# Ternary gated-scan layer followed by modulated attention and MLP layers

A Trainium2 kernel in raw Bass, and a series of changes to it. Each change is traced through the code, then its result is given.

Each engine runs its own program, and semaphores order the programs. A first layer with ternary weights and a gated scan feeds the sequence `SEQ`, which holds two attention layers (the second causal) and four MLPs over two batches. In attention, float32 queries and keys are split into three bf16 pieces by the scalar and vector engines and stacked by DMA into `QZ` and `KZ`; row maxima of eight units (two batches by four head groups) are found, each before its unit's scores, with 16 steps per unit without the causal mask and 11 with it. `schedule` fixes one item order that the tensor and vector engines share through a ring of three PSUM banks: `slots[0]` runs before the 64 score steps and `slots[s + 1]` after step `s`. A "parts" item turns a unit's negated maxima into `nmp`, and the sync engine copies them into rows `MROW` to `MROW + 2` of `QZ` before that unit's scores.

## The inputs

The reference program's inputs, by name, type and shape:

~~~text
x: float32 [2, 512, 128]
cond_1024: float32 [2, 128]
mask_BxS_bk0: bool [2, 512]
L0_cond_wi: float32 [128, 128]
L0_cond_ni: float32 [128]
L0_cond_wf: float32 [128, 128]
L0_cond_nf: float32 [128]
L0_cond_wg: float32 [128, 128]
L0_cond_ng: float32 [128]
L0_cond_wo: float32 [128, 128]
L0_cond_no_: float32 [128]
L0_cond_gn: float32 [128]
L0_cond_wm1: float32 [1024, 128]
L0_cond_nm1: float32 [128]
L0_cond_wm2: float32 [128, 512]
L0_cond_nm2: float32 [512]
L0_cond_wa0: float32 [128, 128]
L0_cond_na0: float32 [128]
L0_cond_wa1: float32 [1152, 128]
L0_cond_na1: float32 [128]
L0_cond_wa2: float32 [128, 576]
L0_cond_na2: float32 [576]
L0_cond_wa3: float32 [768, 128]
L0_cond_ba3: float32 [768]
L0_cond_na3: float32 [128]
L0_cond_wr: float32 [768]
L0_cond_wa4: float32 [768, 768]
L0_cond_ba4: float32 [768]
L0_cond_na4: float32 [768]
L1_cond_w_qkv: float32 [128, 384]
L1_cond_w_proj: float32 [128, 128]
L1_cond_b_proj: float32 [128]
L1_cond_w_fc1: float32 [128, 512]
L1_cond_b_fc1: float32 [512]
L1_cond_w_fc2: float32 [512, 128]
L1_cond_b_fc2: float32 [128]
L1_cond_w_ada: float32 [128, 768]
L1_cond_b_ada: float32 [768]
L2_cond_ada_w: float32 [128, 384]
L2_cond_ada_b: float32 [384]
L2_cond_ssm_w1: float32 [128, 128]
L2_cond_ssm_b1: float32 [128]
L2_cond_ssm_w2: float32 [128, 128]
L2_cond_ssm_b2: float32 [128]
L2_cond_bwd_w1: float32 [128, 128]
L2_cond_bwd_b1: float32 [128]
L2_cond_bwd_w2: float32 [128, 128]
L2_cond_bwd_b2: float32 [128]
L2_cond_ffada_w: float32 [128, 384]
L2_cond_ffada_b: float32 [384]
L2_cond_ff_w1: float32 [128, 256]
L2_cond_ff_b1: float32 [256]
L2_cond_ff_w2: float32 [256, 128]
L2_cond_ff_b2: float32 [128]
L3_cond_Wqkv: float32 [128, 384]
L3_cond_Wproj: float32 [128, 128]
L3_cond_bproj: float32 [128]
L3_cond_W1: float32 [128, 512]
L3_cond_b1: float32 [512]
L3_cond_W2: float32 [512, 128]
L3_cond_b2: float32 [128]
L3_cond_g1: float32 [128]
L3_cond_be1: float32 [128]
L3_cond_g2: float32 [128]
L3_cond_be2: float32 [128]
L3_cond_Wada: float32 [128, 768]
L3_cond_bada: float32 [768]
~~~

## The kernel

This version passes the check below. Parts that the changes do not touch are left out, as marked.

~~~python
import concourse.bass as bass
from concourse import mybir
from contextlib import ExitStack
F32, BF16, U8 = mybir.dt.float32, mybir.dt.bfloat16, mybir.dt.uint8
ACT = mybir.ActivationFunctionType
ALU = mybir.AluOpType
AX = mybir.AxisListType
B, S, D = 2, 512, 128
TB = S // 128
NH, HD = 16, D // 16
HG = 4
ADA = 576
ADC = 5
OUT6 = 6 * D
MAGIC = 12582912.0
SCALE = float(HD) ** -0.5
NEG = -1.0e30
PIECES = (0, 0, 0, 1, 1, 2)
PIECES_K = (0, 1, 2, 0, 1, 0)
KROWS = HD * len(PIECES)
MROW = 96
WA_N = (D, 2 * ADA, ADC * D, OUT6, 6 * OUT6)
WA_AT = (0, D, D + 2 * ADA, D + 2 * ADA + ADC * D, D + 2 * ADA + ADC * D + OUT6)
# ... lines 24 to 28 left out
ROWA = {"na0": 0, "na1": 128, "na2": 256, "na3": 832, "ba3": 960, "wr": 1728, "ba4": 2496, "na4": 3264}
ROWA_N = 4032
ATT_W = {"ada": 0, "qkv": 768, "proj": 1152, "fc1": 1280, "fc2": 1792}
ATT_WN = 2304
L2_W = {"ada": 0, "w1": 768, "w2": 1024, "f1": 1280, "f2": 1536}
L2_WN = 1792
COL = {"ada1": 0, "ada2": 4, "ada3": 8, "b1_1": 12, "b1_2a": 16, "b1_2f": 18, "b1_3": 20, "g1": 24, "be1": 25, "g2": 26, "be2": 27, "c": 28}
COL_N = 30
ROWG_N = 13 * D
def build(nc, x_in, out, wa_in, w0_in, w1_in, w2_in, w3_in, row0_in, rowa_in, rowg_in, col_in, mask_in, c_in, ident_in,
          cmask_in, inv_in, sel_in, fill_in):
    with ExitStack() as ctx:
        def sb(name, shape, dt=F32):
            return ctx.enter_context(nc.sbuf_tensor(name, shape, dt))
        sems = {}
        def sem(name):
            if name not in sems:
                sems[name] = ctx.enter_context(nc.semaphore(name))
            return sems[name]
# ... lines 48 to 51 left out
        QZ = big[:, 0:NH * B * S].rearrange("p (b h t) -> p h b t", h=NH, b=B)
        KZ = big[:, NH * B * S:].rearrange("p (b h t) -> p h b t", h=NH, b=B)
# ... lines 54 to 80 left out
        PS = [ctx.enter_context(nc.psum_tensor(f"ps{i}", [128, 512], F32)) for i in range(2)]
        E = [ctx.enter_context(nc.psum_tensor(f"pe{i}", [128, 2, 512], F32)) for i in range(2)]
        PS += [E[0][:, 0, :], E[0][:, 1, :], E[1][:, 0, :], E[1][:, 1, :]]
        PS += [ctx.enter_context(nc.psum_tensor(f"ps{i}", [128, 512], F32)) for i in range(6, 8)]
# ... lines 85 to 116 left out
        def gated_w(n, b, c):
            w, at = WG0[n] if b == 0 else (wg1, WG1_AT[n])
            return w[:, at + c * D:at + (c + 1) * D]
        def gate_bias(n, b):
            return gbc[:, n // 2, b, n % 2]
        spl = tern[:, 0:6 * B * S].rearrange("p (k i b t) -> p k i b t", k=2, i=3, b=B)
        resid = tern[:, 6 * B * S:6 * B * S + 4 * S].bitcast(F32).rearrange("p (k t) -> p k t", k=2)
        V = [scr[:, 4096 + 2048 * b:6144 + 2048 * b].rearrange("p (t h e) -> p t h e", t=TB, h=NH) for b in range(B)]
        P = scr[:, 0:2 * HG * S].rearrange("p (i h t) -> p i h t", i=2, h=HG)
# ... lines 126 to 128 left out
        nmr = sb("nmr", [128, 16])
        nmp = sb("nmp", [48, 2, 128], BF16)
        oT = scr[:, 8192:9216].rearrange("p (k t) -> p k t", k=2)
        rec = sb("rec", [128, 2, TB, HG])
        o_tok = xn[:, :, :].rearrange("p t (h e) -> p t h e", h=NH)
        onesrow = cmask[0:3, 0, :]
# ... lines 135 to 137 left out
            def link(ins):
                count[0] += 1
                ins.then_inc(sem(name), 1)
                eng.wait_ge(sem(name), count[0])
            return link
        def tiles(b):
            return range(TB * b, TB * b + TB)
        def bt(b):
            return slice(TB * b, TB * b + TB)
        def wide(ap, n=TB):
            return ap.rearrange("p (o k) -> p o k", o=1).broadcast_to([128, n, ap.shape[1]])
        def per_token(ap, k=D):
            return ap.rearrange("p (t o) -> p t o", o=1).broadcast_to([128, ap.shape[1], k])
        def bank3(i):
            return bank[i].rearrange("p (t d) -> p t d", d=D)
        PARTS = ([(4, wa_f, WA_AT[4] + i * 1152, 1152, WA_AT[4] + i * 1152) for i in range(4)]
                 + [(5 + j, w0_f, W0_AT[j], W0_N[j], NWA + W0_AT[j]) for j in range(6)])
        LAYERS = {1: (w1, ATT_W), 2: (w2, L2_W), 3: (w3, ATT_W)}
        NORMS = [(1, 0, 1e-5), (1, 2, 1e-5), (2, 0, 1e-6), (2, 2, 1e-6), (3, 0, 1e-5), (3, 2, 1e-5)]
        MLPS = {1: dict(w=w1, at=ATT_W["fc1"], n=4, bias=COL["b1_1"], func=ACT.Gelu),
                2: dict(w=w2, at=L2_W["w1"], n=2, bias=COL["b1_2a"], func=ACT.Gelu),
                3: dict(w=w2, at=L2_W["f1"], n=2, bias=COL["b1_2f"], func=ACT.Gelu_apprx_tanh),
                5: dict(w=w3, at=ATT_W["fc1"], n=4, bias=COL["b1_3"], func=ACT.Gelu)}
        SEQ = ((0, "att", 1), (1, "mlp", 1), (2, "mlp", 2), (3, "mlp", 3), (4, "att", 3), (5, "mlp", 5))
        def max_steps(causal):
            steps = []
            for qt in range(TB):
                w = 128 * (qt + 1) if causal else S
                hb = max(1, 512 // w) if causal else 1
                hb = 2 if hb == 3 else min(hb, HG)
                for h in range(0, HG, hb):
                    steps.append((qt, list(range(h, min(h + hb, HG))), w))
            return steps
        START = {3: "turn", 6: "qkv", 9: "q_high", 10: "k_high", 11: "low"}
        OUTSIDE = ("turn", "qkv", "q_high", "k_high", "low", "norm")
        LAG = 2
        EARLY = {38: "o_turn", 40: "proj", 42: "norm", 44: "n_turn"}
        MODULATED = 46
        TURNS = [(n, b) for n, _, _ in SEQ for b in range(B) if b or n not in (1, 5)]
        MLP_NO = {n: i for i, n in enumerate(MLPS)}
        TURN_BANK, QK_BANKS, V_BANKS = 4, (2, 3, 6, 2), (5, 3)
        RING = (0, 1, 7)
        def schedule(n):
            maxima = [("max", u, i) for u in range(8) for i in range(n)]
            at, slots = 0, [[]]
            def advance(to):
                nonlocal at
                while at < min(to, len(maxima)):
                    if at in START:
                        slots[-1].append((START[at], 1))
                    slots[-1].append(maxima[at])
                    at += 1
                    if at > n and at % n == LAG:
                        slots[-1].append(("parts", at // n - 1))
            ahead = n + n // 2 + 2
            first = n + 6
            advance(min(first, ahead))
            last = 8 * (len(maxima) - ahead) // n
            for s in range(64):
                slots.append([])
                advance(min(ahead + ((s + 1) * n + 7) // 8, first + (s + 1) * n // 5))
                if s == last + 1:
                    slots[-1].append(("parts", 7))
                if s >= 8 and s % 8 == 5:
                    slots[-1].append(("out", s // 8 - 1))
                if s in EARLY:
                    slots[-1].append((EARLY[s], 0))
            slots.append([("out", 7), ("o_turn", 1), ("proj", 1), ("norm", 1)])
            return slots
        def ring_place(n_max, item):
            ring_items = [x for slot in schedule(n_max) for x in slot if x[0] not in OUTSIDE]
            return ring_items.index(item)
        @block.sync
        def _(sp):
            def load(dst, src, name):
                sp.dma_start(dst, src).then_inc(sem(name), 16)
            load(crow[:], c_in, "ld_cond")
            load(rowa, rowa_in, "ld_cond")
            load(col[:], col_in, "ld_col")
            load(inv[:], inv_in, "ld_const")
            load(sel[:], sel_in, "ld_const")
            load(ident[:], ident_in, "ld_const")
            load(cmask[:], cmask_in, "ld_const")
# ... lines 221 to 229 left out
            load(maskb[:], mask_in, "ld_w123")
            sp.wait_ge(sem("tern"), len(PARTS))
            sp.wait_ge(sem("params_rows"), 1)
            q_and_k = NH * B * S
            for at in (0, q_and_k):
                load(big[KROWS:MROW, at:at + q_and_k], fill_in[0:1, :].broadcast_to([MROW - KROWS, NH * B * S]), "filled")
            load(big[MROW:MROW + 3, q_and_k:], fill_in[1:2, :].broadcast_to([3, NH * B * S]), "filled")
            for a, (layer, causal) in enumerate(((1, False), (3, True))):
                def stack(b, i0, i1):
                    for i in range(i0, i1):
                        qk, j = i // len(PIECES), i % len(PIECES)
                        if j == 0:
                            sp.wait_ge(sem(f"a{a}_split"), 2 * b + qk + 1)
                        dst, piece = ((QZ, PIECES[j]), (KZ, PIECES_K[j]))[qk]
                        sp.dma_start(dst[HD * j:HD * j + HD, :, b, :],
                                     spl[:, qk, piece, b, :]).then_inc(sem(f"a{a}_stack{b}"), 16)
                n_dma = 2 * len(PIECES)
                stack(0, 0, n_dma)
                for u in range(2 * TB):
                    if 1 <= u <= 3:
                        stack(1, (u - 1) * n_dma // 3, u * n_dma // 3)
                    b, g = u // 4, u % 4
                    sp.wait_ge(sem(f"a{a}_nmp"), u + 1)
                    sp.dma_start(QZ[MROW:MROW + 3, HG * g:HG * g + HG, b, :], nmp[:, u % 2]).then_inc(sem(f"a{a}_mrow{u % 2}"), 16)
            for b in range(B):
                sp.wait_ge(sem("x_done"), b + 1)
                sp.dma_start(out[b].rearrange("(t p) d -> p t d", p=128), x_tok[:, bt(b)]).then_inc(sem("stored"), 16)
            sp.wait_ge(sem("stored"), 16 * B)
        @block.gpsimd
        def _(pool):
            link = chained(pool, "pool_chain")
            def inv_root(dst, src, wait, count, done, n):
                pool.wait_ge(sem(wait), count)
                nc.gpsimd.tensor_tensor(dst, src, half[0:src.shape[0], 0:n], ALU.pow).then_inc(sem(done), 1)
            link(nc.gpsimd.memset(half[:], -0.5))
            nc.gpsimd.memset(ones[:], 1.0).then_inc(sem("ones"), 1)
            for k in range(6):
                if k in (2, 4):
                    b = k // 2 - 1
                    inv_root(rstd[:, bt(b)], var[:, bt(b)], "ln_a", b + 1, "ln_a_root", TB)
                inv_root(cst[:, 2:3], cst[:, 1:2], "c_ms", k + 1, "c_root", 1)
            def root(stage, b):
                inv_root(rstd[:, bt(b)], var[:, bt(b)], stage, b + 1, stage + "_root", TB)
            for b in range(B):
                root("ms_a", b)
            pool.wait_ge(sem("ld_w123"), 16 * 5)
# ... lines 276 to 317 left out
            def n_root(n, b):
                inv_root(rstd[:, bt(b)], var[:, bt(b)], "n_var", B * n + b + 1, "n_root", TB)
            for n, kind, layer in SEQ:
# ... lines 321 to 331 left out
                if kind == "att":
                    a = 0 if layer == 1 else 1
                    n_max = len(max_steps(layer == 3))
                    for u in range(8):
# ... lines 336 to 343 left out
                        if u == 5:
                            n_root(n + 1, 0)
                        elif u == 6:
                            add_bias(n + 1, 0)
                if n == 2:
# ... lines 349 to 351 left out
        def _(dve):
            v = nc.vector
            link = chained(dve, "dve_chain")
            def ternary(j, w, at, n, to):
                for lo in range(0, n, 1152):
                    m = min(1152, n - lo)
                    src, dst = w[:, at + lo:at + lo + m], tern[:, to + lo:to + lo + m]
                    v.tensor_scalar(dst, src, wsc[:, j:j + 1], 0.5, ALU.mult, ALU.is_gt)
# ... lines 360 to 397 left out
            def norm_stats(b, eps, done):
                for t in tiles(b):
                    last = v.bn_stats(st6[:, t], x_tok[:, t])
                link(last)
                for t in tiles(b):
                    last = v.bn_aggr(mv[:, t], st6[:, t])
                link(last)
                v.tensor_scalar(var[:, bt(b)], mv[:, bt(b), 1], eps, None, ALU.add).then_inc(sem(done), 1)
            def normed(b, wait, count):
                dve.wait_ge(sem(wait), count)
                for t in tiles(b):
                    last = v.tensor_scalar(xn[:, t], x_tok[:, t], mv[:, t, 0:1], rstd[:, t:t + 1],
                                           ALU.subtract, ALU.mult)
                return last
            dve.wait_ge(sem("ld_cond"), 32)
            def row(name, n):
                return rowa[:, ROWA[name]:ROWA[name] + n]
# ... lines 415 to 444 left out
            def tern_wa(j, lo=0, n=None):
                return lambda: ternary(j, wa_f, WA_AT[j] + lo, n or WA_N[j], WA_AT[j] + lo)
            def nothing():
                pass
            def stats_x(b):
                def f():
                    if b == 0:
                        dve.wait_ge(sem("ld_x"), 16)
                    norm_stats(b, 1e-6, "ln_a")
                return f
            def normed_x(b):
                return lambda: link(normed(b, "ln_a_root", b + 1))
            def clip(i0, i1):
                def f():
                    for i in range(i0, i1):
                        _, w, at, n, _ = PARTS[i]
                        dve.wait_ge(sem("rounded"), i + 1)
                        v.tensor_scalar(w[:, at:at + n], w[:, at:at + n], MAGIC + 1.0, MAGIC - 1.0, ALU.min,
                                        ALU.max).then_inc(sem("clipped"), 1)
                return f
            def main_scales():
                dve.wait_ge(sem("ld_w0"), 16)
                weight_scales(2, 4, 11)
                dve.sem_inc(sem("wscales"), 1)
# ... lines 469 to 510 left out
            def mean_square(b, wait, src, n, eps, done):
                dve.wait_ge(sem(wait), b + 1)
                v.tensor_scalar(var[:, bt(b)], src, 1.0 / n, eps, ALU.mult, ALU.add).then_inc(sem(done), 1)
# ... lines 514 to 527 left out
            def amax(b, m, src):
                return v.tensor_reduce(q4[:, 0, m, bt(b)], src, AX.X, ALU.max, apply_absolute_value=True)
            def ints(b, m, wait, count, bk, done):
                dve.wait_ge(sem(wait), count)
                v.tensor_scalar(qT[:, m, b], bank[bk], MAGIC, None, ALU.subtract).then_inc(sem(done), 1)
# ... lines 533 to 541 left out
            def a_product(b, m):
                name = ("ni", "nf", "ng")[m]
                link(v.tensor_tensor(vq[m][:, bt(b)], mx[:, bt(b)], wide(row0[:, ROW0[name]:ROW0[name] + D]), ALU.mult))
                link(amax(b, m, vq[m][:, bt(b)]))
            def a_factors(b):
                dve.wait_ge(sem("ms_a_root"), b + 1)
                factors(b, slice(0, 3), slice(WI, WI + 3), rstd[:, bt(b)], "fac_a")
            def a_ints(b, m):
                ints(b, m, "qm_aT", 3 * b + m + 1, 4 * b + (0, 2, 0)[m], "qT_a")
            def a_dequantised(b):
                dve.wait_ge(sem("y_a"), b + 1)
                for m, bk in enumerate((1, 3, 2)):
                    last = v.tensor_tensor(vq[m][:, bt(b)], bank3(4 * b + bk), per_token(q4[:, 4, m, bt(b)]), ALU.mult)
                last.then_inc(sem("yd_a"), 1)
            def scan_input(b):
                dve.wait_ge(sem("sig_a"), b + 1)
                link(v.tensor_tensor(vq[0][:, bt(b)], vq[0][:, bt(b)], sg[0][:, bt(b)], ALU.mult))
                v.tensor_tensor(vq[0][:, bt(b)], vq[0][:, bt(b)], sg[1][:, bt(b)], ALU.mult).then_inc(sem("iv"), 1)
            def scan(b):
                dve.wait_ge(sem("fT"), b + 1)
                v.tensor_tensor_scan(oT[:, b], hT[:, b], bank[4 * b], 0.0, ALU.mult, ALU.add).then_inc(sem("scan"), 1)
            def gated_scan(b):
                dve.wait_ge(sem("o_tok"), b + 1)
                dve.wait_ge(sem("gg"), b + 1)
                v.tensor_tensor(vq[0][:, bt(b)], bank3(4 * b + 3), vq[2][:, bt(b)], ALU.mult).then_inc(sem("u_a"), 1)
            def o_product(b):
                dve.wait_ge(sem("u_a"), b + 1)
                link(v.tensor_tensor(vq[1][:, bt(b)], vq[0][:, bt(b)], wide(row0[:, ROW0["no"]:ROW0["no"] + D]), ALU.mult))
                amax(b, 0, vq[1][:, bt(b)])
# ... lines 571 to 578 left out
            def o_factors(b):
                s = bt(b)
                dve.wait_ge(sem("ms_u_root"), b + 1)
                link(v.tensor_tensor(rr[:, 1, s], rr[:, 1, s], rstd[:, s], ALU.mult))
                factors(b, 0, WO, rr[:, 1, s], "fac_o")
            def o_residual(b):
                link(gated_add(b, 0, "y_o", 4 * b + 1, 2 * D))
                norm_stats(b, 1e-6, "ln_b")
            def b_product(b):
                dve.wait_ge(sem("mx_b"), b + 1)
                link(v.tensor_tensor(xn[:, bt(b)], mx[:, bt(b)], wide(row0[:, ROW0["nm1"]:ROW0["nm1"] + D]), ALU.mult))
                link(amax(b, 0, xn[:, bt(b)]))
            def b_factors(b):
                dve.wait_ge(sem("ms_b_root"), b + 1)
                factors(b, 0, WM1, rstd[:, bt(b)], "fac_b")
            def hidden(t):
                dve.wait_ge(sem("h_sig"), t + 1)
                v.tensor_tensor(hu[:, t], bank[3 + 2 * (t % 2)], hv[:, t], ALU.mult).then_inc(sem("hu"), 1)
            def hidden_max(t):
                dve.wait_ge(sem("hv"), t + 1)
                ins = v.tensor_reduce(q4[:, 0, 1, t:t + 1], hv[:, t], AX.X, ALU.max, apply_absolute_value=True)
                if t % TB == TB - 1:
                    link(ins)
# ... lines 602 to 605 left out
                link(v.tensor_tensor(ssq[:, 3, s], ssq[:, 3, s], dq, ALU.mult))
                link(v.tensor_tensor(ssq[:, 3, s], ssq[:, 3, s], dq, ALU.mult))
                v.tensor_scalar(var[:, s], ssq[:, 3, s], 1.0 / 512, 1e-8, ALU.mult, ALU.add).then_inc(sem("ms_h"), 1)
            def h_factors(b):
                s = bt(b)
                dve.wait_ge(sem("ms_h_root"), b + 1)
                link(v.tensor_tensor(rr[:, 2, s], q4[:, 4, 0, s], rstd[:, s], ALU.mult))
                factors(b, 1, WM2, rr[:, 2, s], "fac_h")
            def h_ints(t):
                dve.wait_ge(sem("hqT_ps"), t + 1)
                if t >= 2:
                    dve.wait_ge(sem("h_out"), t - 1)
                v.tensor_scalar(hqT[:, t % 2], bank[t % 2], MAGIC, None, ALU.subtract).then_inc(sem("hqT"), 1)
            def norm(n, b):
                norm_stats(b, NORMS[n][2], "n_var")
                n_normed(n, b)
            def h_residual(b):
                dve.wait_ge(sem("h_out"), TB * (b + 1))
                link(gated_add(b, 1, None, 6 + b, 5 * D))
                norm_stats(b, NORMS[0][2], "n_var")
            def n_normed(n, b):
                normed(b, "n_root", B * n + b + 1).then_inc(sem("n_xn"), 1)
            def less_high(a, b, qk):
                k = 2 * b + qk
                dve.wait_ge(sem(f"a{a}_hi"), k + 1)
                v.tensor_tensor(resid[:, qk], bank[QK_BANKS[k]], spl[:, qk, 0, b], ALU.subtract).then_inc(sem(f"a{a}_r"), 1)
            def low(a, b, qk):
                dve.wait_ge(sem(f"a{a}_mid"), 2 * b + qk + 1)
                v.tensor_tensor(spl[:, qk, 2, b], resid[:, qk], spl[:, qk, 1, b], ALU.subtract).then_inc(sem(f"a{a}_split"), 1)
            def split_qk(a, b):
                less_high(a, b, 0)
                less_high(a, b, 1)
                low(a, b, 0)
                low(a, b, 1)
            def values(a, b):
                dve.wait_ge(sem(f"a{a}_v"), b + 1)
                if a == 0 and b == 0:
                    dve.wait_ge(sem("v_ready"), 2)
                v.tensor_copy(V[b][:, :, :, 0:8].rearrange("p t h e -> p (t h) e"),
                              bank[V_BANKS[b]].rearrange("p (t e) -> p t e", e=8)).then_inc(sem(f"a{a}_vs"), 1)
            for b in range(B):
                modulated(b, None, 0, "mx_a")
            for b in range(B):
                mean_square(b, "ss_a", ssq[:, 0, bt(b)], D, 1e-8, "ms_a")
            for m in range(3):
                a_product(0, m)
            a_factors(0)
            for m in range(3):
                a_product(1, m)
                a_ints(0, m)
            a_factors(1)
            a_dequantised(0)
            for m in range(3):
                a_ints(1, m)
            scan_input(0)
            a_dequantised(1)
# ... lines 662 to 693 left out
            hidden_max(TB - 1)
            h_mean_square(0)
            hidden(TB + 1)
            h_factors(0)
            hidden_max(TB)
            hidden(TB + 2)
            h_ints(0)
            hidden_max(TB + 1)
            hidden(TB + 3)
            h_ints(1)
            hidden_max(TB + 2)
            h_ints(2)
            hidden_max(TB + 3)
            h_mean_square(1)
            h_ints(3)
            h_factors(1)
            h_residual(0)
            h_ints(TB)
            h_ints(TB + 1)
            n_normed(0, 0)
            h_ints(TB + 2)
            h_ints(TB + 3)
            split_qk(0, 0)
            h_residual(1)
            n_normed(0, 1)
            for n, kind, layer in SEQ:
                if kind == "att":
                    a, causal = (0, False) if layer == 1 else (1, True)
                    if a == 1:
                        split_qk(a, 0)
                    values(a, 0)
                    steps = max_steps(causal)
                    ring = 0
                    for item, u, *step_ in (x for slot in schedule(len(steps)) for x in slot):
                        if item in OUTSIDE:
                            if item == "norm":
                                n_normed(n + 1, u)
                            elif item == "q_high":
                                less_high(a, u, 0)
                            elif item == "k_high":
                                low(a, u, 0)
                                less_high(a, u, 1)
                            elif item == "low":
                                low(a, u, 1)
                                values(a, u)
                            continue
                        src = bank[RING[ring % len(RING)]]
                        ring += 1
                        if item == "n_turn":
                            continue
                        dve.wait_ge(sem(f"a{a}_ring"), ring)
                        if item == "max":
                            qt, hs, w = steps[step_[0]]
                            if u >= 2 and step_[0] == 0:
                                dve.wait_ge(sem(f"a{a}_nm3"), u - 1)
                            dst = nm[:, u % 2].rearrange("p (h t) -> p h t", t=TB)[:, hs[0]:hs[-1] + 1, qt]
                            v.tensor_reduce(dst, src[:, 0:w * len(hs)].rearrange("p (h w) -> p h w", w=w),
                                            AX.X, ALU.max, negate=True).then_inc(sem(f"a{a}_max"), 1)
                        elif item == "parts":
                            if u >= 2:
                                dve.wait_ge(sem(f"a{a}_mrow{u % 2}"), 16 * (u // 2))
                            v.tensor_copy(nmp[:, u % 2], src.bitcast(BF16)[0:48, 0:128]).then_inc(sem(f"a{a}_nmp"), 1)
                        elif item == "o_turn":
                            v.tensor_copy(hT[:, u], src).then_inc(sem(f"a{a}_oTs"), 1)
                        elif item == "proj":
                            dve.wait_ge(sem("n_bias"), B * n + u + 1)
                            v.tensor_tensor(x_tok[:, bt(u)], x_tok[:, bt(u)], src.rearrange("p (t d) -> p t d", d=D),
                                            ALU.add).then_inc(sem(f"a{a}_x"), 1)
                            dve.wait_ge(sem(f"a{a}_x"), u + 1)
                            norm_stats(u, NORMS[n + 1][2], "n_var")
                        else:
                            b, g = u // 4, u % 4
                            src = src.rearrange("p (t h r) -> p t h r", t=TB, h=HG)
                            link(v.reciprocal(rec[:, u % 2], src[:, :, :, 8]))
                            v.tensor_tensor(o_tok[:, bt(b), HG * g:HG * g + HG, :], src[:, :, :, 0:8],
                                            rec[:, u % 2].rearrange("p t (h o) -> p t h o", o=1).broadcast_to([128, TB, HG, 8]),
                                            ALU.mult).then_inc(sem(f"a{a}_otok"), 1)
                else:
                    for b in range(B):
                        dve.wait_ge(sem("n_y"), B * MLP_NO[n] + b + 1)
                        dve.wait_ge(sem("n_bias"), B * n + b + 1)
                        if n == 2:
                            for i, t in enumerate(tiles(b)):
# ... lines 777 to 783 left out
                        else:
                            norm(n + 1, b)
        @block.scalar
        def _(act):
# ... lines 788 to 799 left out
            def magnitudes(j, src, to, n):
                return s_.activation(tern[:, to:to + n], src[:, 0:n], ACT.Abs, accum_out=absum[:, j:j + 1])
            def rounded(i):
                j, w, at, n, _ = PARTS[i]
                src = w[:, at:at + n]
                s_.activation(src, src, ACT.Identity, bias=magic[:, 0:1], scale=wsc[:, j:j + 1]).then_inc(sem("rounded"), 1)
# ... lines 806 to 844 left out
            def table(func):
                s_.activation(warm[:], ones[:, 0:1], func)
# ... lines 847 to 885 left out
            def gate(t):
                act.wait_ge(sem("h_ps"), t + 1)
                s_.activation(hv[:, t], bank[2 + 2 * (t % 2)], ACT.Silu, scale=q4[:, 4, 0, t:t + 1]).then_inc(sem("h_sig"), 1)
# ... lines 889 to 893 left out
            def quantised_hidden(t):
                act.wait_ge(sem("fac_h"), t // TB + 1)
                s_.activation(hv[:, t], hv[:, t], ACT.Identity, bias=magic[:, 0:1],
                              scale=q4[:, 3, 1, t:t + 1]).then_inc(sem("qm_h"), 1)
# ... lines 898 to 900 left out
                hidden_squares(t - 1)
                if t > TB:
                    quantised_hidden(t - TB - 1)
            hidden_squares(B * TB - 1)
            for t in range(TB - 1, B * TB):
                quantised_hidden(t)
            def modulate(n, b, src, name, count):
                l, k, _ = NORMS[n]
                act.wait_ge(sem(name), count)
                if n == 0:
                    act.wait_ge(sem("gates"), 3)
                s_.activation(hT[:, b], src, ACT.Identity, bias=modc[:, l - 1, k, b:b + 1],
                              scale=modc[:, l - 1, k + 1, b:b + 1]).then_inc(sem("n_hT"), 1)
            for n, kind, layer in SEQ:
                if kind == "att":
                    a, causal = (0, False) if layer == 1 else (1, True)
                    for b in range(B):
                        modulate(n, b, bank[TURN_BANK], "n_T", TURNS.index((n, b)) + 1)
                        for qk in range(2):
                            i = 2 * b + qk
                            act.wait_ge(sem(f"a{a}_qk"), i + 1)
                            s_.copy(spl[:, qk, 0, b], bank[QK_BANKS[i]]).then_inc(sem(f"a{a}_hi"), 1)
                        for qk in range(2):
                            i = 2 * b + qk
                            act.wait_ge(sem(f"a{a}_r"), i + 1)
                            s_.copy(spl[:, qk, 1, b], resid[:, qk]).then_inc(sem(f"a{a}_mid"), 1)
                    def unit_out(u):
                        act.wait_ge(sem(f"a{a}_pv"), TB * (u + 1))
                        if u >= 2:
                            act.wait_ge(sem(f"a{a}_otok"), u - 1)
                        s_.copy(oT[:, u % 2], bank[6]).then_inc(sem(f"a{a}_pvs"), 1)
                    e = 0
                    table(ACT.Exp)
                    for u in range(8):
                        for kt in range(TB):
                            q0 = 128 * kt if causal else 0
                            for p in range(2):
                                if kt == 1 and p == 1 and u >= 1:
                                    unit_out(u - 1)
                                if e == MODULATED:
                                    r = ring_place(len(max_steps(causal)), ("n_turn", 0))
                                    modulate(n + 1, 0, bank[RING[r % len(RING)]], f"a{a}_ring", r + 1)
                                e += 1
                                act.wait_ge(sem(f"a{a}_sc"), e)
                                if TB * u + kt >= 2:
                                    act.wait_ge(sem(f"a{a}_pv"), TB * u + kt - 1)
# ... lines 947 to 963 left out
        def _(pe):
# ... lines 965 to 969 left out
            def rows_product(k, n, wj, outs):
                nch = (n + 127) // 128
                pe.wait_ge(sem("c_q"), k)
                for c in range(nch):
                    m = min(128, n - 128 * c)
                    last = t_.transpose(bank[0][0:m, 2 * c:2 * c + 2], cq[:, 128 * c:128 * c + m], ident[0:2, 0:2])
                last.then_inc(sem("c_qT"), 1)
                pe.wait_ge(sem("c_qTs"), k)
                width = WA_N[wj] // nch if wj != 2 else D
                for bk, lo, m in outs:
                    for c in range(nch):
                        r = min(128, n - 128 * c)
                        at = WA_AT[wj] + c * width + lo
                        last = t_.matmul(bank[bk][0:2, 0:m], cqT[0:r, 2 * c:2 * c + 2], tern[0:r, at:at + m],
# ... lines 984 to 1007 left out
            for b in range(B):
                t_.matmul(bank[4 * b], sel[:, b], cs[:, 2 * D:OUT6], start=True, stop=True).then_inc(sem("pbc_rest"), 1)
            def turn(bk, src, b, done=None):
                for i, t in enumerate(tiles(b)):
                    last = t_.transpose(bank[bk][:, i * D:(i + 1) * D], src[:, t], ident[:])
                if done:
                    last.then_inc(sem(done), 1)
# ... lines 1015 to 1021 left out
            for b in range(B):
                pe.wait_ge(sem("pbc_copied"), b + 1)
                for m in range(2):
                    pe.wait_ge(sem("qm_a"), 3 * b + m + 1)
                    turn(4 * b + 2 * m, vq[m], b, "qm_aT")
                pe.wait_ge(sem("qm_a"), 3 * b + 3)
                pe.wait_ge(sem("qT_a"), 3 * b + 1)
                turn(4 * b, vq[2], b, "qm_aT")
                pe.wait_ge(sem("qT_a"), 3 * b + 3)
                product(4 * b + 1, 0, b, WI)
                product(4 * b + 3, 1, b, WF)
                product(4 * b + 2, 2, b, WG).then_inc(sem("y_a"), 1)
            for b in range(B):
                pe.wait_ge(sem("iv"), b + 1)
                pe.wait_ge(sem("f"), b + 1)
                turn(4 * b, vq[0], b)
                turn(4 * b + 1, mx, b, "ifT")
                pe.wait_ge(sem("scan"), b + 1)
                for i in range(TB):
                    last = t_.transpose(bank[4 * b + 3][:, i * D:(i + 1) * D], oT[:, b, i * D:(i + 1) * D], ident[:])
                last.then_inc(sem("o_tok"), 1)
            for b in range(B):
                pe.wait_ge(sem("qm_o"), b + 1)
                turn(4 * b, vq[1], b, "qm_oT")
                pe.wait_ge(sem("qT_o"), b + 1)
                product(4 * b + 1, 0, b, WO).then_inc(sem("y_o"), 1)
# ... lines 1048 to 1072 left out
            pe.wait_ge(sem("qm_b"), 1)
            turn(2, xn, 0, "qm_bT")
            hidden_product(0)
            hidden_product(1)
            pe.wait_ge(sem("qm_b"), 2)
            turn(6, xn, 1, "qm_bT")
            for t in range(2, B * TB - 1):
                hidden_product(t)
            turned_hidden(0)
            hidden_product(B * TB - 1)
            def attention_turn(n, b):
                pe.wait_ge(sem("n_xn"), B * n + b + 1)
                turn(TURN_BANK, xn, b, "n_T")
            def attention_products(n, b):
                layer = SEQ[n][2]
                a = 0 if layer == 1 else 1
                w, at = LAYERS[layer][0], ATT_W["qkv"]
                pe.wait_ge(sem("n_hT"), B * n + b + 1)
                for qk in range(2):
                    if b == 1 and qk == 1:
                        pe.wait_ge(sem(f"a{a}_split"), 1)
                    t_.matmul(bank[QK_BANKS[2 * b + qk]], w[:, at + qk * D:at + (qk + 1) * D], hT[:, b],
                              start=True, stop=True).then_inc(sem(f"a{a}_qk"), 1)
                if b == 1:
# ... lines 1097 to 1116 left out
            for n, kind, layer in SEQ:
                if kind == "att":
# ... lines 1119 to 1126 left out
                    def consumed(r):
                        if kinds[r] == "n_turn":
                            pe.wait_ge(sem("n_hT"), B * (n + 1) + 1)
                            return
                        name = {"max": "max", "parts": "nmp", "out": "otok", "o_turn": "oTs", "proj": "x"}[kinds[r]]
                        pe.wait_ge(sem(f"a{a}_{name}"), kinds[:r + 1].count(kinds[r]))
                    def ring_item(item, u, i=0):
                        if item in OUTSIDE:
                            if item == "turn":
                                attention_turn(n, u)
                            elif item == "qkv":
                                attention_products(n, u)
                            return
                        b, g = u // 4, u % 4
                        r = len(kinds)
                        kinds.append(item)
                        if r >= len(RING):
                            consumed(r - len(RING))
                        dst = bank[RING[r % len(RING)]]
                        if item == "parts":
                            pe.wait_ge(sem(f"a{a}_nm3"), u + 1)
                            last = t_.transpose(dst.bitcast(BF16)[0:48, 0:128], nm3[:, u % 2].rearrange("p i k -> p (i k)"),
                                                cmask[:, 0])
                        elif item == "out":
                            pe.wait_ge(sem(f"a{a}_pvs"), u + 1)
                            for k in range(TB):
                                last = t_.transpose(dst[:, k * D:(k + 1) * D], oT[:, u % 2, k * D:(k + 1) * D], ident[:])
                        elif item in ("o_turn", "n_turn"):
                            if item == "o_turn":
                                pe.wait_ge(sem(f"a{a}_otok"), 4 * (u + 1))
                            else:
                                pe.wait_ge(sem("n_xn"), B * (n + 1) + u + 1)
                            for k, t in enumerate(tiles(u)):
                                last = t_.transpose(dst[:, k * D:(k + 1) * D], xn[:, t], ident[:])
                        elif item == "proj":
                            pe.wait_ge(sem(f"a{a}_oTs"), u + 1)
                            pe.wait_ge(sem("wg"), 6)
# ... lines 1164 to 1166 left out
                        else:
# ... lines 1168 to 1171 left out
                            for k, h in enumerate(hs):
                                o = dst[:, k * wd:(k + 1) * wd]
                                last = t_.matmul(o, QZ[0:MROW, HG * g + h, b, qt * 128:(qt + 1) * 128],
                                                 KZ[0:MROW, HG * g + h, b, 0:wd], start=True, stop=not causal)
                                if causal:
                                    last = t_.matmul(o[:, wd - 128:wd], cmask[:, 0], cmask[:, 1], start=False, stop=True)
                        last.then_inc(sem(f"a{a}_ring"), 1)
                    def probs_out(u, kt):
                        b, g = u // 4, u % 4
                        q0 = 128 * kt if causal else 0
                        pe.wait_ge(sem(f"a{a}_p"), 2 * (TB * u + kt + 1))
                        if kt == 0 and u >= 1:
                            pe.wait_ge(sem(f"a{a}_pvs"), u)
                        for h in range(HG):
                            last = t_.matmul(bank[6][32 * h:32 * h + 32, q0:S], V[b][:, kt, HG * g + h, :],
                                             P[:, kt % 2, h, q0:S], start=(kt == 0), stop=(kt == TB - 1),
                                             tile_position=(0, 32 * h))
                        last.then_inc(sem(f"a{a}_pv"), 1)
                    pe.wait_ge(sem(f"a{a}_stack0"), 16 * 2 * len(PIECES))
                    pe.wait_ge(sem("filled"), 16 * 3)
                    pe.wait_ge(sem("n_var"), B * n + 2)
                    for x in slots[0]:
                        ring_item(*x)
                    pe.wait_ge(sem(f"a{a}_split"), 4)
                    pe.wait_ge(sem(f"a{a}_vs"), 2)
                    for s in range(64):
                        u, kt, p = s // 8, s // 2 % 4, s % 2
                        b, g = u // 4, u % 4
                        q0 = 128 * kt if causal else 0
                        if kt == 0 and p == 0:
                            pe.wait_ge(sem(f"a{a}_mrow{u % 2}"), 16 * (u // 2 + 1))
                        if s >= 2:
                            pe.wait_ge(sem(f"a{a}_p"), s - 1)
                        for j in range(2):
                            h = HG * g + 2 * p + j
                            o = E[s % 2][:, j, q0:S]
                            last = t_.matmul(o, KZ[0:MROW + 3, h, b, kt * 128:(kt + 1) * 128],
                                             QZ[0:MROW + 3, h, b, q0:S], start=True, stop=not causal)
                            if causal:
                                last = t_.matmul(o[:, 0:128], cmask[:, 0], cmask[:, 2], start=False, stop=True)
                        last.then_inc(sem(f"a{a}_sc"), 1)
                        for x in slots[s + 1]:
                            ring_item(*x)
                        if p == 1 and s > 1:
                            probs_out((s - 2) // 8, (s - 2) // 2 % 4)
                    probs_out(7, TB - 1)
                    pe.wait_ge(sem("n_hT"), B * (n + 1) + 1)
                    for c in range(4):
                        ring_item(*slots[65][c])
                        mlp_in(n + 1, 0, c)
                else:
                    m = MLPS[n]
                    for b in range(B):
                        if (n, b) in TURNS and b == 0:
                            pe.wait_ge(sem("n_xn"), B * n + 1)
                            turn(0, xn, 0, "n_T")
                        if (n, b) in TURNS:
                            pe.wait_ge(sem("n_hT"), B * n + b + 1)
                            for c in range(m["n"]):
                                mlp_in(n, b, c)
                        if b == 0:
                            pe.wait_ge(sem("n_xn"), B * n + 2)
                            turn(1, xn, 1, "n_T")
                        pe.wait_ge(sem(f"n{n}_hid"), m["n"] * (b + 1))
                        for i in range(TB):
# ... lines 1237 to 1240 left out
def kernel(**inputs):
# ... lines 1242 to 1246 left out
    def z(name):
        return g["L0_cond_" + name]
    def chunks(w, n):
        return w.reshape(n, 128, -1).transpose(1, 0, 2).reshape(128, -1)
# ... lines 1251 to 1254 left out
    def by_feature(w):
        qk = w[:, :2 * D].reshape(D, 2, NH, HD).transpose(0, 1, 3, 2).reshape(D, 2 * D)
        return np.concatenate([qk, w[:, 2 * D:]], 1)
    w1 = np.concatenate([g["L1_cond_w_ada"], by_feature(g["L1_cond_w_qkv"]), g["L1_cond_w_proj"], g["L1_cond_w_fc1"],
                         chunks(g["L1_cond_w_fc2"], 4)], 1)
# ... lines 1260 to 1280 left out
    arrays = {
# ... lines 1282 to 1285 left out
        "inv": np.tile(np.array([1.0 / k for k in numel], np.float32), (128, 1)), "sel": sel,
# ... lines 1287 to 1290 left out
    ap = {k: nc.dram_tensor("in_" + k, v.shape, mybir.dt.from_np(v.dtype), kind="ExternalInput").ap()
          for k, v in arrays.items()}
    out = nc.dram_tensor("out_x", (B, S, D), F32, kind="ExternalOutput").ap()
# ... lines 1294 to 1298 left out
~~~

## The check

Each version is built for the chip and then run in the instruction-level simulator with its race detector on. The run must end, and the outputs must be finite and agree with the reference within bounds. A version can fail by a data race (a PSUM bank conflict among them), a semaphore race, a deadlock, NaN or inf, wrong values, a read of memory that it has not written, or a refusal by the build. The simulator fills memory that was never written with NaN and refuses most reads of bytes that still belong to an earlier tile.

## Change 1, to the kernel above

~~~diff
--- before.py
+++ after.py
@@ -168,9 +168,9 @@
                 for h in range(0, HG, hb):
                     steps.append((qt, list(range(h, min(h + hb, HG))), w))
             return steps
-        START = {3: "turn", 6: "qkv", 9: "q_high", 10: "k_high", 11: "low"}
-        OUTSIDE = ("turn", "qkv", "q_high", "k_high", "low", "norm")
-        LAG = 2
+        START = {3: "turn", 6: "qkv", 9: "split"}
+        OUTSIDE = ("turn", "qkv", "split", "norm")
+        LAG = 4
         EARLY = {38: "o_turn", 40: "proj", 42: "norm", 44: "n_turn"}
         MODULATED = 46
         TURNS = [(n, b) for n, _, _ in SEQ for b in range(B) if b or n not in (1, 5)]
~~~

The change replaces the schedule items "q_high", "k_high" and "low" with one item "split" at step 9, and raises LAG from 2 to 4. Two things are to be checked: whether every "parts" item is queued before the tensor engine's wait on its a{a}_mrow semaphore, and whether the vector engine's OUTSIDE branch runs less_high, low and values for "split", so that a{a}_split reaches 4.

`advance` puts 22 maxima in `slots[0]` for 16 steps and 17 for 11, because `first` is `n + 6`. With `LAG` 4, ("parts", u) for u up to 6 follows maximum `(u + 1) * n + 4`, so the first one, at 20 or 15, is in `slots[0]`. By `slots[8 * u]` the advance has reached at least 16u + 22 against 16u + 20, or 11u + 17 against 11u + 15. The last is placed at step 52 or 51, ahead of step 56. This place holds.

The vector engine's `if item in OUTSIDE:` branch tests "norm", "q_high", "k_high" and "low", then runs `continue`. "split" matches none, so batch 1 gets no `less_high`, `low` or `values`. `split_qk(0, 0)` leaves `a0_r` and `a0_split` at 2.

The scalar engine stops at `a0_r` 3. The tensor engine issues the 23 ring items of `slots[0]`, then waits for `a0_split` 4. The vector engine consumes those 23 and waits for `a0_ring` 24, which lies behind that wait. The sync engine waits for `a0_split` 3. Nothing can raise it.

Verdict: it deadlocks.

Result: the version deadlocked.

~~~text
DeadlockException: Deadlock detected!
simulate(): machine quiescent with 27 timeline(s) still parked — deadlock:
  core 0 I-1216: parked on SemWait { wait: SyncWait { sync_type: semaphore, id: 212, ant_name: Some("a0_ring"), wait_mode: sem_ge_imm, wait_value: Some(24), wait_reg: None }, receive_overhead_ns: 7 }
  core 0 I-1218: parked on DeviceAcquire { device: Engine { engine: DVE, component: WAIT_STAGE }, role: OTHER, parts: DeviceParts { mask: 65535, mode: 0 } }
  core 0 I-1220: parked on DeviceAcquire { device: Engine { engine: DVE, component: WAIT_STAGE }, role: OTHER, parts: DeviceParts { mask: 65535, mode: 0 } }
  core 0 I-1222: parked on DeviceAcquire { device: Engine { engine: DVE, component: WAIT_STAGE }, role: OTHER, parts: DeviceParts { mask: 65535, mode: 0 } }
[cut]
~~~

## Change 2, to the kernel above

~~~diff
--- before.py
+++ after.py
@@ -168,9 +168,9 @@
                 for h in range(0, HG, hb):
                     steps.append((qt, list(range(h, min(h + hb, HG))), w))
             return steps
-        START = {3: "turn", 6: "qkv", 9: "q_high", 10: "k_high", 11: "low"}
-        OUTSIDE = ("turn", "qkv", "q_high", "k_high", "low", "norm")
-        LAG = 2
+        START = {10: "turn", 12: "qkv", 14: "split"}
+        OUTSIDE = ("turn", "qkv", "split", "norm")
+        LAG = 4
         EARLY = {38: "o_turn", 40: "proj", 42: "norm", 44: "n_turn"}
         MODULATED = 46
         TURNS = [(n, b) for n, _, _ in SEQ for b in range(B) if b or n not in (1, 5)]
@@ -189,13 +189,12 @@
                     at += 1
                     if at > n and at % n == LAG:
                         slots[-1].append(("parts", at // n - 1))
-            ahead = n + n // 2 + 2
-            first = n + 6
-            advance(min(first, ahead))
+            ahead = n + 14
+            advance(ahead)
             last = 8 * (len(maxima) - ahead) // n
             for s in range(64):
                 slots.append([])
-                advance(min(ahead + ((s + 1) * n + 7) // 8, first + (s + 1) * n // 5))
+                advance(ahead + ((s + 1) * n + 7) // 8)
                 if s == last + 1:
                     slots[-1].append(("parts", 7))
                 if s >= 8 and s % 8 == 5:
@@ -250,7 +249,7 @@
                         stack(1, (u - 1) * n_dma // 3, u * n_dma // 3)
                     b, g = u // 4, u % 4
                     sp.wait_ge(sem(f"a{a}_nmp"), u + 1)
-                    sp.dma_start(QZ[MROW:MROW + 3, HG * g:HG * g + HG, b, :], nmp[:, u % 2]).then_inc(sem(f"a{a}_mrow{u % 2}"), 16)
+                    sp.dma_start(QZ[MROW:MROW + 3, HG * g:HG * g + HG, b, :], nmp[:, u % 2]).then_inc(sem(f"a{a}_mrow"), 16)
             for b in range(B):
                 sp.wait_ge(sem("x_done"), b + 1)
                 sp.dma_start(out[b].rearrange("(t p) d -> p t d", p=128), x_tok[:, bt(b)]).then_inc(sem("stored"), 16)
@@ -625,18 +624,12 @@
                 norm_stats(b, NORMS[0][2], "n_var")
             def n_normed(n, b):
                 normed(b, "n_root", B * n + b + 1).then_inc(sem("n_xn"), 1)
-            def less_high(a, b, qk):
+            def split_qk(a, b, qk):
                 k = 2 * b + qk
                 dve.wait_ge(sem(f"a{a}_hi"), k + 1)
                 v.tensor_tensor(resid[:, qk], bank[QK_BANKS[k]], spl[:, qk, 0, b], ALU.subtract).then_inc(sem(f"a{a}_r"), 1)
-            def low(a, b, qk):
-                dve.wait_ge(sem(f"a{a}_mid"), 2 * b + qk + 1)
+                dve.wait_ge(sem(f"a{a}_mid"), k + 1)
                 v.tensor_tensor(spl[:, qk, 2, b], resid[:, qk], spl[:, qk, 1, b], ALU.subtract).then_inc(sem(f"a{a}_split"), 1)
-            def split_qk(a, b):
-                less_high(a, b, 0)
-                less_high(a, b, 1)
-                low(a, b, 0)
-                low(a, b, 1)
             def values(a, b):
                 dve.wait_ge(sem(f"a{a}_v"), b + 1)
                 if a == 0 and b == 0:
@@ -713,14 +706,16 @@
             n_normed(0, 0)
             h_ints(TB + 2)
             h_ints(TB + 3)
-            split_qk(0, 0)
+            split_qk(0, 0, 0)
+            split_qk(0, 0, 1)
             h_residual(1)
             n_normed(0, 1)
             for n, kind, layer in SEQ:
                 if kind == "att":
                     a, causal = (0, False) if layer == 1 else (1, True)
                     if a == 1:
-                        split_qk(a, 0)
+                        for qk in range(2):
+                            split_qk(a, 0, qk)
                     values(a, 0)
                     steps = max_steps(causal)
                     ring = 0
@@ -728,13 +723,9 @@
                         if item in OUTSIDE:
                             if item == "norm":
                                 n_normed(n + 1, u)
-                            elif item == "q_high":
-                                less_high(a, u, 0)
-                            elif item == "k_high":
-                                low(a, u, 0)
-                                less_high(a, u, 1)
-                            elif item == "low":
-                                low(a, u, 1)
+                            elif item == "split":
+                                for qk in range(2):
+                                    split_qk(a, u, qk)
                                 values(a, u)
                             continue
                         src = bank[RING[ring % len(RING)]]
@@ -751,7 +742,7 @@
                                             AX.X, ALU.max, negate=True).then_inc(sem(f"a{a}_max"), 1)
                         elif item == "parts":
                             if u >= 2:
-                                dve.wait_ge(sem(f"a{a}_mrow{u % 2}"), 16 * (u // 2))
+                                dve.wait_ge(sem(f"a{a}_mrow"), 16 * (u - 1))
                             v.tensor_copy(nmp[:, u % 2], src.bitcast(BF16)[0:48, 0:128]).then_inc(sem(f"a{a}_nmp"), 1)
                         elif item == "o_turn":
                             v.tensor_copy(hT[:, u], src).then_inc(sem(f"a{a}_oTs"), 1)
@@ -920,8 +911,6 @@
                             i = 2 * b + qk
                             act.wait_ge(sem(f"a{a}_qk"), i + 1)
                             s_.copy(spl[:, qk, 0, b], bank[QK_BANKS[i]]).then_inc(sem(f"a{a}_hi"), 1)
-                        for qk in range(2):
-                            i = 2 * b + qk
                             act.wait_ge(sem(f"a{a}_r"), i + 1)
                             s_.copy(spl[:, qk, 1, b], resid[:, qk]).then_inc(sem(f"a{a}_mid"), 1)
                     def unit_out(u):
@@ -1199,7 +1188,7 @@
                         b, g = u // 4, u % 4
                         q0 = 128 * kt if causal else 0
                         if kt == 0 and p == 0:
-                            pe.wait_ge(sem(f"a{a}_mrow{u % 2}"), 16 * (u // 2 + 1))
+                            pe.wait_ge(sem(f"a{a}_mrow"), 16 * (u + 1))
                         if s >= 2:
                             pe.wait_ge(sem(f"a{a}_p"), s - 1)
                         for j in range(2):
~~~

The change merges the split steps into split_qk, moves their start, simplifies schedule with ahead at n + 14, and counts all nmp row DMAs on one semaphore, a{a}_mrow. Two things are to be checked: whether each row DMA, the eighth included, is issued only after the previous one's completion is awaited, for both step counts, and whether scalar and vector engines order a{a}_hi, a{a}_r and a{a}_mid compatibly.

On the tensor engine, step `8 * (u - 1)` waits for `a{a}_mrow` at `16 * u`, covering row DMA u - 1. With 16 steps, parts 1 to 6 fall after step 8u - 6 and parts 7 after step 50, all behind that wait. With 11 steps `ahead` is 25: parts 1 to 6 fall after step 8u - 8, but `last` is 504 // 11 = 45, so parts 7 follows step 46, ahead of step 48's wait for 112. The eighth DMA is thus unordered against the seventh, a semaphore race.

Both engines finish index k through `a{a}_hi`, `a{a}_r` and `a{a}_mid` before k + 1, so the second place holds.

A deadlock comes sooner, after step 40 of the causal attention. There `advance` goes from 80 to 82, so parts 6 (at 81) enters `slots[41]` before ("proj", 0). Parts 6 waits for `a1_nm3` 7. The gpsimd unit loop, which supplies `nm3` in lines left out, stops after unit 5 in `n_root(n + 1, 0)`, waiting for `n_var` 11. Only the vector engine's "proj" branch raises `n_var` to 11, and the tensor engine's "proj" stands behind parts 6.

Verdict: it deadlocks.

Result: the version deadlocked.

~~~text
DeadlockException: Deadlock detected!
simulate(): machine quiescent with 16 timeline(s) still parked — deadlock:
  Core 0: PE waits for PL, PL waits for DVE, DVE waits for PE.
  Core 0: PE is stuck at I-4666 (Matmult, kernel.py:1137): a1_nm3 (Sem157) is 6 and must be >= 7. PL I-488 (TensorTensor, kernel.py:340) would add 1, but comes 4 instructions after I-480, where PL is stuck; 1 more instruction would add to it.
  Core 0: PL is stuck at I-480 (TensorTensor, kernel.py:262): n_var (Sem148) is 10 and must be >= 11. DVE I-1906 (TensorScalarPtr, kernel.py:404) would add 1, but comes 13 instruc
~~~

## Change 3, to the kernel above

~~~diff
--- before.py
+++ after.py
@@ -168,9 +168,9 @@
                 for h in range(0, HG, hb):
                     steps.append((qt, list(range(h, min(h + hb, HG))), w))
             return steps
-        START = {3: "turn", 6: "qkv", 9: "q_high", 10: "k_high", 11: "low"}
-        OUTSIDE = ("turn", "qkv", "q_high", "k_high", "low", "norm")
-        LAG = 2
+        START = {10: "turn", 12: "qkv", 14: "split"}
+        OUTSIDE = ("turn", "qkv", "split", "norm")
+        LAG = 4
         EARLY = {38: "o_turn", 40: "proj", 42: "norm", 44: "n_turn"}
         MODULATED = 46
         TURNS = [(n, b) for n, _, _ in SEQ for b in range(B) if b or n not in (1, 5)]
@@ -189,13 +189,12 @@
                     at += 1
                     if at > n and at % n == LAG:
                         slots[-1].append(("parts", at // n - 1))
-            ahead = n + n // 2 + 2
-            first = n + 6
-            advance(min(first, ahead))
+            ahead = 2 * n - 2
+            advance(ahead)
             last = 8 * (len(maxima) - ahead) // n
             for s in range(64):
                 slots.append([])
-                advance(min(ahead + ((s + 1) * n + 7) // 8, first + (s + 1) * n // 5))
+                advance(ahead + ((s + 1) * n + 7) // 8)
                 if s == last + 1:
                     slots[-1].append(("parts", 7))
                 if s >= 8 and s % 8 == 5:
@@ -625,18 +624,12 @@
                 norm_stats(b, NORMS[0][2], "n_var")
             def n_normed(n, b):
                 normed(b, "n_root", B * n + b + 1).then_inc(sem("n_xn"), 1)
-            def less_high(a, b, qk):
+            def split_qk(a, b, qk):
                 k = 2 * b + qk
                 dve.wait_ge(sem(f"a{a}_hi"), k + 1)
                 v.tensor_tensor(resid[:, qk], bank[QK_BANKS[k]], spl[:, qk, 0, b], ALU.subtract).then_inc(sem(f"a{a}_r"), 1)
-            def low(a, b, qk):
-                dve.wait_ge(sem(f"a{a}_mid"), 2 * b + qk + 1)
+                dve.wait_ge(sem(f"a{a}_mid"), k + 1)
                 v.tensor_tensor(spl[:, qk, 2, b], resid[:, qk], spl[:, qk, 1, b], ALU.subtract).then_inc(sem(f"a{a}_split"), 1)
-            def split_qk(a, b):
-                less_high(a, b, 0)
-                less_high(a, b, 1)
-                low(a, b, 0)
-                low(a, b, 1)
             def values(a, b):
                 dve.wait_ge(sem(f"a{a}_v"), b + 1)
                 if a == 0 and b == 0:
@@ -713,14 +706,16 @@
             n_normed(0, 0)
             h_ints(TB + 2)
             h_ints(TB + 3)
-            split_qk(0, 0)
+            split_qk(0, 0, 0)
+            split_qk(0, 0, 1)
             h_residual(1)
             n_normed(0, 1)
             for n, kind, layer in SEQ:
                 if kind == "att":
                     a, causal = (0, False) if layer == 1 else (1, True)
                     if a == 1:
-                        split_qk(a, 0)
+                        for qk in range(2):
+                            split_qk(a, 0, qk)
                     values(a, 0)
                     steps = max_steps(causal)
                     ring = 0
@@ -728,13 +723,9 @@
                         if item in OUTSIDE:
                             if item == "norm":
                                 n_normed(n + 1, u)
-                            elif item == "q_high":
-                                less_high(a, u, 0)
-                            elif item == "k_high":
-                                low(a, u, 0)
-                                less_high(a, u, 1)
-                            elif item == "low":
-                                low(a, u, 1)
+                            elif item == "split":
+                                for qk in range(2):
+                                    split_qk(a, u, qk)
                                 values(a, u)
                             continue
                         src = bank[RING[ring % len(RING)]]
@@ -920,8 +911,6 @@
                             i = 2 * b + qk
                             act.wait_ge(sem(f"a{a}_qk"), i + 1)
                             s_.copy(spl[:, qk, 0, b], bank[QK_BANKS[i]]).then_inc(sem(f"a{a}_hi"), 1)
-                        for qk in range(2):
-                            i = 2 * b + qk
                             act.wait_ge(sem(f"a{a}_r"), i + 1)
                             s_.copy(spl[:, qk, 1, b], resid[:, qk]).then_inc(sem(f"a{a}_mid"), 1)
                     def unit_out(u):
~~~

The change merges the split steps into split_qk, finishing one of Q and K before the other, starts them later, and sets LAG to 4 and ahead to 2 * n - 2. Two things are to be checked: whether scalar and vector engines meet a{a}_hi, a{a}_r and a{a}_mid in compatible order, and whether every "parts" item precedes the tensor engine's wait on its a{a}_mrow semaphore for both step counts.

For each index i the scalar engine copies the high piece (`a{a}_hi`), waits for `a{a}_r` at i + 1, then copies the middle piece (`a{a}_mid`). `split_qk` waits for `a{a}_hi` at k + 1, raises `a{a}_r`, waits for `a{a}_mid` at k + 1 and raises `a{a}_split`. Both go through 0 to 3 in turn, so each wait is for the other engine's preceding instruction. "turn", "qkv" and "split" stand before maxima 10, 12 and 14, all in `slots[0]`, which holds 30 or 20, so `a{a}_split` reaches 4.

("parts", u) follows maximum 16u + 20 or 11u + 15. `slots[0]` contains parts 0, and by `slots[8 * u]` the advance has reached 16u + 30 or 11u + 20, so parts 1 to 6 precede step 8u's wait. `last` is 49 for both counts, so parts 7 follows step 50, ahead of step 56.

Parts 6 falls after step 42 or 43, behind ("proj", 0) after step 40. Thus `n_root(n + 1, 0)`, which gpsimd runs after unit 5, gets its `n_var` without needing parts 6.

Verdict: it passes the check.

Result: the version passed the check.

## Change 4, on top of change 3

~~~diff
--- before.py
+++ after.py
@@ -170,7 +170,7 @@
             return steps
         START = {10: "turn", 12: "qkv", 14: "split"}
         OUTSIDE = ("turn", "qkv", "split", "norm")
-        LAG = 4
+        LAG = 2
         EARLY = {38: "o_turn", 40: "proj", 42: "norm", 44: "n_turn"}
         MODULATED = 46
         TURNS = [(n, b) for n, _, _ in SEQ for b in range(B) if b or n not in (1, 5)]
@@ -189,7 +189,7 @@
                     at += 1
                     if at > n and at % n == LAG:
                         slots[-1].append(("parts", at // n - 1))
-            ahead = 2 * n - 2
+            ahead = n + 8
             advance(ahead)
             last = 8 * (len(maxima) - ahead) // n
             for s in range(64):
@@ -249,7 +249,7 @@
                         stack(1, (u - 1) * n_dma // 3, u * n_dma // 3)
                     b, g = u // 4, u % 4
                     sp.wait_ge(sem(f"a{a}_nmp"), u + 1)
-                    sp.dma_start(QZ[MROW:MROW + 3, HG * g:HG * g + HG, b, :], nmp[:, u % 2]).then_inc(sem(f"a{a}_mrow{u % 2}"), 16)
+                    sp.dma_start(QZ[MROW:MROW + 3, HG * g:HG * g + HG, b, :], nmp[:, u % 2]).then_inc(sem(f"a{a}_mrow"), 16)
             for b in range(B):
                 sp.wait_ge(sem("x_done"), b + 1)
                 sp.dma_start(out[b].rearrange("(t p) d -> p t d", p=128), x_tok[:, bt(b)]).then_inc(sem("stored"), 16)
@@ -742,7 +742,7 @@
                                             AX.X, ALU.max, negate=True).then_inc(sem(f"a{a}_max"), 1)
                         elif item == "parts":
                             if u >= 2:
-                                dve.wait_ge(sem(f"a{a}_mrow{u % 2}"), 16 * (u // 2))
+                                dve.wait_ge(sem(f"a{a}_mrow"), 16 * (u - 1))
                             v.tensor_copy(nmp[:, u % 2], src.bitcast(BF16)[0:48, 0:128]).then_inc(sem(f"a{a}_nmp"), 1)
                         elif item == "o_turn":
                             v.tensor_copy(hT[:, u], src).then_inc(sem(f"a{a}_oTs"), 1)
@@ -1188,7 +1188,7 @@
                         b, g = u // 4, u % 4
                         q0 = 128 * kt if causal else 0
                         if kt == 0 and p == 0:
-                            pe.wait_ge(sem(f"a{a}_mrow{u % 2}"), 16 * (u // 2 + 1))
+                            pe.wait_ge(sem(f"a{a}_mrow"), 16 * (u + 1))
                         if s >= 2:
                             pe.wait_ge(sem(f"a{a}_p"), s - 1)
                         for j in range(2):
~~~

The change lowers LAG to 2 and ahead to n + 8, and replaces the two alternating row semaphores with one, a{a}_mrow. Two things are to be checked: whether "split" for the second batch still falls in slots[0], before the tensor engine waits for a{a}_split at 4, and whether each DMA from nmp is issued only after a wait has covered the previous one's a{a}_mrow increments.

`advance(ahead)` fills `slots[0]` with 24 maxima for 16 steps and 19 for 11. "turn", "qkv" and "split" stand before maxima 10, 12 and 14, so all three are inside it. The vector engine then runs `split_qk` for both values of `qk` and `values(a, u)`, which brings `a{a}_split` to 4 and `a{a}_vs` to 2 before the tensor engine awaits them.

The Trainium skill's DMA page warns that two DMAs in flight on one semaphore can meet a wait early. Row DMA u is issued after `a{a}_nmp` reaches u + 1, hence after the tensor engine's parts u. Step `8 * (u - 1)` waits for `a{a}_mrow` at `16 * u`, all increments of DMA u - 1. Parts 1 to 6 follow step 8u - 4 (16 steps) or 8u - 6 (11), and parts 7 follows step 53 or 51, against step 48. Each lies behind that wait and ahead of step 8u, so one row DMA is in flight at a time.

Parts 6, after step 44 or 42, also stays behind ("proj", 0) at step 40, whose `n_var` gpsimd's `n_root` needs.

Verdict: it passes the check.

Result: the version passed the check.

## Change 5, on top of change 4

~~~diff
--- before.py
+++ after.py
@@ -170,7 +170,7 @@
             return steps
         START = {10: "turn", 12: "qkv", 14: "split"}
         OUTSIDE = ("turn", "qkv", "split", "norm")
-        LAG = 2
+        LAG = 8
         EARLY = {38: "o_turn", 40: "proj", 42: "norm", 44: "n_turn"}
         MODULATED = 46
         TURNS = [(n, b) for n, _, _ in SEQ for b in range(B) if b or n not in (1, 5)]
@@ -189,7 +189,7 @@
                     at += 1
                     if at > n and at % n == LAG:
                         slots[-1].append(("parts", at // n - 1))
-            ahead = n + 8
+            ahead = n + 14
             advance(ahead)
             last = 8 * (len(maxima) - ahead) // n
             for s in range(64):
~~~

The change raises LAG from 2 to 8 and ahead from n + 8 to n + 14, which moves the maxima and "parts" items within the slots. Two things are to be checked: whether every "parts" item, including the separately placed last one, follows the tensor engine's a{a}_mrow wait for the preceding row DMA, and whether each precedes the wait for its own, at both step counts.

Row DMA u is issued once `a{a}_nmp` reaches u + 1, hence after the tensor engine's parts u. Step `8 * (u - 1)` waits for `a{a}_mrow` at `16 * u`, which covers DMA u - 1. Parts 1 to 6 follow step 8u - 4 with 16 steps and 8u - 6 with 11, behind that wait. Parts 7 is placed at `last + 1`. With 16 steps `last` is 8 * 98 // 16 = 49, so it follows step 50. With 11 steps `ahead` is 25 and `last` is 8 * 63 // 11 = 45, so it follows step 46, ahead of step 48's wait for 112.

Parts 0 is in `slots[0]`, and every other one precedes step 8u, so the second place holds.

In the causal attention, the vector engine's parts 7 waits for `a1_mrow` only up to `16 * (u - 1)` = 96, which covers DMA 5. DMA 7 can then start with DMA 6 in flight. The Trainium skill's DMA page says that increments of a later DMA can fill an earlier one's count, so `a1_mrow` can reach 112 before unit 6's rows have landed: a semaphore race, harmful on a chip too.

Verdict: it fails with a semaphore race.

Result: the version failed with a semaphore race.

~~~text
SemaphoreRace: SP (I-161) increments semaphore 120:a1_mrow from 112 to 128 and is not ordered after PE (I-4767)'s wait for it >= 112, which can be met by SP (I-159) (incremented it to 112) and also by this update: on hardware the wait may pass after either.
~~~
